# A change to a kernel

A Trainium2 kernel in raw Bass. Each change is traced through the code before it is run; then its result is given, and at the end why.

## The inputs

The reference program's inputs, by name, type and shape:

~~~text
x: float32 [6250, 256]
src: int32 [200000]
dst: int32 [200000]
L0_gnn_Wv: float32 [256, 256]
L0_gnn_bv: float32 [256]
L0_gnn_wq: float32 [256]
L0_gnn_bq: float32 []
L0_gnn_wk: float32 [256]
L0_gnn_bk: float32 []
L1_gnn_W1: float32 [256, 256]
L1_gnn_W2: float32 [256, 256]
L1_gnn_b: float32 [256]
~~~

## The kernel

This version passes the check below. Parts that the changes do not touch are left out, as marked.

~~~python
import concourse.bass as bass
from concourse import mybir
from contextlib import ExitStack
N, D, E = 6250, 256, 200000
P = 125
NB = N // P
T = 34
TC = T // 2
WIN = T * 128
RMAX = -(-E // WIN)
TW = 264
ONE, QC, RS = D, D + 1, D
EC = E // P
SPL = 160
NS = E // SPL
HT = EC // NB
BIG = 1e28
NODST = 7000.0
UP = 1
# ... lines 20 to 27 stand in the diff
    tab0 = nc.dram_tensor("tab0", (N, TW), f32).ap()
    tab1 = nc.dram_tensor("tab1", (N, TW), f32).ap()
    x1d = nc.dram_tensor("x1d", (N, D), f32).ap()
    ctx = ExitStack()
    with ctx:
        def sb(name, shape, dt=f32):
            return ctx.enter_context(nc.sbuf_tensor(name, shape, dt))
        def pb(name, shape, dt=f32):
            return ctx.enter_context(nc.psum_tensor(name, shape, dt))
        def sem(name):
# ... lines 38 to 44 stand in the diff
        oh_lo = oh_lo_m[:].rearrange("p (t s) -> p t s", s=P)
        oh_hi = sb("oh_hi", [P, HT, NB], bf16)
        src_lo = sb("src_lo", [P, EC], u8)
        src_hi = sb("src_hi", [P, EC], u8)
        slot_i = sb("slot_i", [128, 128], i32)
        slot = sb("slot", [128, 128])
        slot_b = sb("slot_b", [128, 128], bf16)
# ... lines 52 to 58 stand in the diff
        first = sb("first", [128, RMAX + 1])
        later = sb("later", [128, RMAX + 1])
        rstep_i = sb("rstep_i", [1, RMAX + 1], i32)
        rstep = sb("rstep", [1, RMAX + 1])
        Wv_s = sb("Wv_s", [128, 2, D])
# ... lines 64 to 70 stand in the diff
        nmr = sb("nmr", [P, NB])
        rstd1 = sb("rstd1", [P, NB])
        nmr1 = sb("nmr1", [P, NB])
        kcol = sb("kcol", [P, NB])
        mcol = sb("mcol", [P, NB])
        outdeg = sb("outdeg", [P, NB])
        sod = sb("sod", [P, NB])
        rso = sb("rso", [P, NB])
        filled = sb("filled", [P, NB])
        stats = sb("stats", [P, NB, 6])
        hn = [sb(f"hn{h}", [P, D]) for h in range(2)]
        hT = [sb(f"hT{h}", [128, 4, P]) for h in range(2)]
        trow = [sb(f"trow{h}", [P, TW]) for h in range(2)]
        junk = sb("junk", [P, D])
        xt = [sb(f"xt{h}", [P, D]) for h in range(2)]
        x1t = [sb(f"x1t{h}", [P, D]) for h in range(2)]
# ... lines 87 to 95 stand in the diff
        chunk_f = sb("chunk_f", [NB + 1, SPL])
        chunk_i = sb("chunk_i", [NB + 1, 1], u32)
        st_row = sb("st_row", [1, NB + 1])
        gap = sb("gap", [1, NB])
        rnd_f = sb("rnd_f", [1, RMAX + 4])
        rnd = sb("rnd", [1, 1], i32)
# ... lines 102 to 105 left out
        dsts = wts[0][0:P, :, :].rearrange("p a b -> p (a b)")[:, EC:2 * EC].bitcast(i32)
# ... lines 107 to 110 left out
        XH = NB // 2
        xs = [rows[h][0:P, :, :].rearrange("p a b -> p (a b)")[:, 0:XH * D]
              .rearrange("p (t d) -> p t d", d=D) for h in range(2)]
        ps_q = pb("ps_q", [128, 512])
        ps_k = pb("ps_k", [128, 512])
        ps_m = pb("ps_m", [128, 512])
        ps_h = pb("ps_h", [128, 512])
        ps_a = [pb(f"ps_a{h}", [128, 512]) for h in range(2)]
        ps_t = pb("ps_t", [128, 4, 128])
        ps_o = pb("ps_o", [128, 512])
        ps_tt = [ps_t[:], ps_o[:].rearrange("p (c n) -> p c n", n=128)]
        names = """edges_in consts_in x_in0 x_in1 xhalf iotas dve_iota pairs_made pairs_out pads_made split_made
# ... lines 123 to 139 stand in the diff
            return col.unsqueeze(1).to_broadcast([col.shape[0], n, w])
        def over_slots(col, n, w):
            return col.unsqueeze(2).to_broadcast([col.shape[0], n, w])
        def settle(eng):
            eng.sem_inc(S["settled"], 1)
# ... lines 145 to 148 left out
        def _(sp):
# ... lines 150 to 152 left out
            for h in range(2):
                sp.dma_start(xs[h], xv[:, h * XH:(h + 1) * XH, :]).then_inc(S[f"x_in{h}"], 16)
            sp.wait_ge(S["split_made"], 1)
            sp.dma_start(splits.rearrange("(p s) -> p s", p=P), spl_s[:]).then_inc(S["split_out"], 16)
            sp.wait_ge(S["split_out"], 16)
            sp.dma_start(spl_b, splits.unsqueeze(0).to_broadcast([NB + 1, NS])).then_inc(S["split_in"], 16)
            sp.wait_ge(S["pairs_made"], 1)
# ... lines 160 to 165 stand in the diff
            sp.dma_start(st_row[:], startd.unsqueeze(0)).then_inc(S["start_in"], 16)
            sp.wait_ge(S["pairs_out"], 32)
            sp.wait_ge(S["windows_made"], 1)
            sp.dma_start(wind, win).then_inc(S["windows_out"], 16)
            with sp.Fori(0, XH) as p:
                for h in range(2):
                    sp.wait_ge(S["h_row"], UP + 2 * p + h + 1)
                    sp.dma_start(tab0[bass.ds((2 * p + h) * P, P), :], trow[h][:]).then_inc(S["pre_tab"], 16)
# ... lines 174 to 189 stand in the diff
            sp.wait_ge(S["f_out0"], 16 + KR * 16)
            sp.wait_ge(S["f_out1"], 16 + KR * 16)
            sp.wait_ge(S["rs_made"], 1)
            with nc.allow_non_contiguous_dma(reason="one column of the table"):
                sp.dma_start(tab1.rearrange("(t p) c -> p t c", p=P)[:, :, RS:RS + 1], rso[:].unsqueeze(2)) \
                    .then_inc(S["rs_out"], 16)
            with sp.Fori(0, R) as r:
# ... lines 197 to 210 stand in the diff
            nc.gpsimd.iota(slot_i[:], [[1, 128]], base=0, channel_multiplier=0).then_inc(S["iotas"], 1)
# ... lines 212 to 218 stand in the diff
            nc.gpsimd.memset(first[:, 1:RMAX + 1], 0.0).then_inc(S["iotas"], 1)
            nc.gpsimd.memset(outdeg[:], 0.0).then_inc(S["iotas"], 1)
            nc.gpsimd.memset(mcol[:], -1e30).then_inc(S["iotas"], 1)
            for h in range(2):
                nc.gpsimd.memset(trow[h][:, D:TW], 0.0).then_inc(S["pool_c"], 1)
                pool.wait_ge(S["pool_c"], h + 1)
                nc.gpsimd.memset(trow[h][:, ONE:ONE + 1], 1.0).then_inc(S["iotas"], 1)
            nc.gpsimd.memset(padi[:, :, 0:1], 0).then_inc(S["pool_c"], 1)
# ... lines 227 to 233 stand in the diff
            nc.gpsimd.tensor_scalar(tmp_hi, tmp_hi, -0.5, None, ALU.add).then_inc(S["pool_c"], 1)
            pool.wait_ge(S["pool_c"], 6)
            nc.gpsimd.tensor_scalar(tmp_hi, tmp_hi, MAGIC, None, ALU.add).then_inc(S["pool_c"], 1)
            pool.wait_ge(S["pool_c"], 7)
            nc.gpsimd.tensor_scalar(tmp_hi, tmp_hi, -MAGIC, None, ALU.add).then_inc(S["pool_c"], 1)
            pool.wait_ge(S["pool_c"], 8)
            nc.gpsimd.tensor_copy(src_hi[:], tmp_hi).then_inc(S["lohi"], 1)
            nc.gpsimd.tensor_scalar(tmp_lo, tmp_hi, -float(P), None, ALU.mult).then_inc(S["lohi"], 1)
# ... lines 242 to 247 left out
            R = rounds(pool)
# ... lines 249 to 266 left out
        def _(dve):
            V = nc.vector
            made = [0, 0]
            def own(ins):
                made[0] += 1
                ins.then_inc(S["dve_c"], 1)
                dve.wait_ge(S["dve_c"], made[1] + made[0])
            dve.wait_ge(S["edges_in"], 32)
# ... lines 275 to 281 stand in the diff
            own(V.tensor_copy(base[:], base_i[:]))
            own(V.tensor_copy(rstep[:], rstep_i[:]))
            V.tensor_scalar(ident[:], slot[:], part[:, 0:1], None, ALU.is_equal).then_inc(S["dve_iota"], 1)
            own(V.tensor_scalar(thr[:], part[:], float(P), None, ALU.mult))
# ... lines 286 to 291 left out
            for h in range(2):
                dve.wait_ge(S[f"x_in{h}"], 16)
                for t in range(XH):
                    last = V.bn_stats(stats[:, h * XH + t, :], xs[h][:, t, :])
# ... lines 296 to 311 left out
            V.tensor_tensor(src_lo[:], tmp_lo, srcs, ALU.add).then_inc(S["lohi"], 1)
# ... lines 313 to 316 left out
            own(V.tensor_scalar(win, win, float(E), None, ALU.min))
            own(V.tensor_tensor(gap[:], st_row[:, 1:NB + 1], st_row[:, 0:NB], ALU.subtract))
            own(V.tensor_reduce(rnd_f[:, 0:1], gap[:], AX.X, ALU.max))
            own(V.tensor_scalar(rnd_f[:, 2:2 + RMAX], rstep[:, 0:RMAX], rnd_f[:, 0:1], None, ALU.is_lt))
            own(V.tensor_reduce(rnd_f[:, 1:2], rnd_f[:, 2:2 + RMAX], AX.X, ALU.add))
            V.tensor_scalar(rnd[:], rnd_f[:, 1:2], 1.0, None, ALU.max).then_inc(S["windows_made"], 1)
# ... lines 323 to 329 stand in the diff
                    made[1] = start + (2 * p + h) * n_own
                    t = 2 * p + h
                    dve.wait_ge(S["h_ps"], t + 1)
                    if h == 0:
                        dve.wait_ge(S["pre_tab"], 16 + 32 * p)
                    own(V.tensor_tensor(trow[h][:, 0:D], ps_a[h][0:P, 0:D], bv_s[:], ALU.add))
                    own(V.tensor_tensor_reduce(out=junk[:], in0=trow[h][:, 0:D], in1=wq_s[:], scale=1.0, scalar=0.0,
# ... lines 337 to 441 stand in the diff
                    k = j + R * XH
                    for h in range(2):
                        i, b = 2 * j + h, 2 * p + h
                        col = bass.ds(b, 1)
                        made[0], made[1] = 0, start0 + n_pre + i * n_own
# ... lines 447 to 453 left out
                        dve.wait_ge(S[f"used{h}1"], UP + k)
                        own(V.tensor_tensor(w[:], over_tiles(slot[:, 0:P], T, P), over_slots(ndl[h][:], T, P), ALU.is_equal))
                        for c in range(2):
                            part_ = w[:, c * TC:(c + 1) * TC, :]
                            dve.wait_ge(S[f"got{h}{c}"], TC * 16 * (k + 1))
                            V.tensor_tensor(part_, part_,
# ... lines 460 to 468 stand in the diff
                        V.scalar_tensor_tensor(out=F[h][:], in0=av, scalar=rso[:, col], in1=F[h][:],
                                               op0=ALU.mult, op1=ALU.mult).then_inc(S["up_made"], 1)
                        dve.wait_ge(S["o_ps"], i + 1)
                        dve.wait_ge(S[f"y_out{h}"], 16 + 16 * j)
                        own(V.scalar_tensor_tensor(out=y[h][:], in0=ps_o[0:P, 0:D], scalar=filled[:, col], in1=b1_s[:],
                                                   op0=ALU.mult, op1=ALU.add))
                        dve.sem_inc(S["o_read"], 1)
# ... lines 476 to 488 left out
        def _(act):
            A = nc.scalar
            for w_s, w_d in ((Wv_s, Wv), (W1_s, W1), (W2_s, W2)):
                act.dma_start(w_s[:], w_d.rearrange("(c p) n -> p c n", p=128)).then_inc(S["consts_in"], 16)
            for r_s, r_d in ((bv_s, bv), (wq_s, wq), (wk_s, wk), (b1_s, b1)):
                act.dma_start(r_s[:], r_d.unsqueeze(0).to_broadcast([P, D])).then_inc(S["consts_in"], 16)
            for c, s_d in enumerate((bq, bk)):
                act.dma_start(bqk[:, c:c + 1], s_d.unsqueeze(0).to_broadcast([P, 1])).then_inc(S["consts_in"], 16)
            for n, name in enumerate(stores):
                act.dma_start(primed[:, n:n + 1], bq.unsqueeze(0)).then_inc(S[name], 16)
# ... lines 499 to 541 stand in the diff
                with act.Fori(0, XH) as p:
                    j = r * XH + p
                    for h in range(2):
                        i, b = 2 * j + h, 2 * p + h
                        col = bass.ds(b, 1)
                        act.wait_ge(S[f"x1_in{h}"], 16 * (j + 1))
                        act.wait_ge(S["upT_made"], UP + i)
                        A.activation(F[h][:], xt[h][:], ACT.Relu, bias=nmr1[:, col],
# ... lines 550 to 555 stand in the diff
                        act.dma_start(out[bass.ds(b * P, P), :], y[h][:]).then_inc(S[f"y_out{h}"], 16)
        @block.tensor
        def _(pe):
            TE = nc.tensor
            for name in counters:
# ... lines 561 to 582 stand in the diff
                for c in range(2):
                    pe.wait_ge(S[f"w_made{h}{c}"], UP + k + 1)
                    for t in range(c * TC, (c + 1) * TC):
                        last = TE.matmul(ps_a[h][0:P, 0:width], wts[h][:, t, :], rows[h][:, t, 0:width],
                                         start=(t == 0), stop=(t == T - 1))
                    last.then_inc(S[f"used{h}{c}"], 1)
            with pe.Fori(0, R) as r:
                with pe.Fori(0, XH) as p:
# ... lines 591 to 603 stand in the diff
                        for t in range(HT):
                            last = TE.matmul(ps_h[0:P, 0:NB], oh_lo[:, t, :], oh_hi[:, t, :], start=(t == 0), stop=(t == HT - 1))
                        last.then_inc(S["hist_ps"], 1)
            with pe.Fori(0, R) as r:
                with pe.Fori(0, XH) as p:
# ... lines 609 to 644 left out
~~~

## The check

Each version is built for the chip and then run in the instruction-level simulator with its race detector on. The run must end, and the outputs must be finite and agree with the reference within bounds. A version can fail by a data race, a semaphore race, a deadlock, NaN or inf, wrong values, a read of memory that it has not written, or a refusal by the build. The simulator fills memory that was never written with NaN and refuses most reads of bytes that still belong to an earlier tile.

## Change 1, to the kernel above

~~~diff
--- before.py
+++ after.py
@@ -20,8 +20,11 @@
 MAGIC = 12582912.0
 def gnn(nc, x, src, dst, Wv, bv, wq, bq, wk, bk, W1, W2, b1, out):
     f32, bf16, i32, u32, u8 = mybir.dt.float32, mybir.dt.bfloat16, mybir.dt.int32, mybir.dt.uint32, mybir.dt.uint8
+    i16 = mybir.dt.int16
     ALU, ACT, AX = mybir.AluOpType, mybir.ActivationFunctionType, mybir.AxisListType
     edges = nc.dram_tensor("edges", (E + WIN, 2), i32).ap()
+    dst16 = nc.dram_tensor("dst16", (E + WIN,), i16).ap()
+    accd = nc.dram_tensor("accd", (N, D + 1), f32).ap()
     splits = nc.dram_tensor("splits", (NS,), f32).ap()
     startd = nc.dram_tensor("startd", (NB + 1,), f32).ap()
     wind = nc.dram_tensor("wind", (1, RMAX * NB), i32).ap()
@@ -38,7 +41,17 @@
             return ctx.enter_context(nc.semaphore(name))
         rows = [sb(f"rows{h}", [128, T, TW]) for h in range(2)]
         wts = [sb(f"wts{h}", [128, T, P]) for h in range(2)]
-        acc = sb("acc", [P, NB, D + 1])
+        acc_old = [sb(f"acc_old{h}", [P, D + 1]) for h in range(2)]
+        acc_new = [sb(f"acc_new{h}", [P, D + 1]) for h in range(2)]
+        dT = [sb(f"dT{h}", [P, WIN], i16) for h in range(2)]
+        node_i = sb("node_i", [P, NB], i32)
+        node = sb("node", [P, NB])
+        k3 = sb("k3", [P, NB, 3], bf16)
+        k_rest = sb("k_rest", [P, NB])
+        m3 = sb("m3", [P, 3], bf16)
+        ew = [sb(f"ew{h}", [128, 6, T]) for h in range(2)]
+        d16 = sb("d16", [P, EC], i16)
+        pad16 = sb("pad16", [128, T], i16)
         edge = [sb(f"edge{h}", [128, T, 2], i32) for h in range(2)]
         ndl = [sb(f"ndl{h}", [128, T]) for h in range(2)]
         oh_lo_m = sb("oh_lo_m", [P, HT * P], bf16)
@@ -52,7 +65,6 @@
         part_i = sb("part_i", [128, 1], i32)
         part = sb("part", [128, 1])
         ident = sb("ident", [128, 128])
-        ones = sb("ones", [128, 128])
         base_i = sb("base_i", [128, NB], i32)
         base = sb("base", [128, NB])
         thr = sb("thr", [128, 1])
@@ -64,7 +76,7 @@
         W1_s = sb("W1_s", [128, 2, D])
         W2_s = sb("W2_s", [128, 2, D])
         bv_s, wq_s, wk_s, b1_s = (sb(n, [P, D]) for n in ("bv_s", "wq_s", "wk_s", "b1_s"))
-        primed = sb("primed", [1, 8])
+        primed = sb("primed", [1, 12])
         bqk = sb("bqk", [P, 2])
         mv = sb("mv", [P, NB, 2])
         rstd = sb("rstd", [P, NB])
@@ -87,9 +99,10 @@
         U, F = x1t, hn
         y = [sb(f"y{h}", [P, D]) for h in range(2)]
         qm = sb("qm", [128, 3, P])
-        dk = sb("dk", [P, P])
-        dm = sb("dm", [P, P])
-        sm = sb("sm", [P, 12])
+        sc = sb("sc", [P, 8])
+        corr = [sb(f"corr{h}", [P, 2]) for h in range(2)]
+        sf = sb("sf", [P, 6])
+        sm = sb("sm", [P, 4])
         spl_s = sb("spl_s", [P, EC // SPL])
         cnt = sb("cnt", [NB + 1, 6])
         chunk = sb("chunk", [NB + 1, SPL], i32)
@@ -123,17 +136,17 @@
             split_out split_in chunk_at chunk_in start_made start_out start_in windows_made windows_out lohi
             pre_std pre_rstd pre_scaled hn_made hn_T hT_made h_ps h_row pre_tab
             edge_in0 edge_in1 ndl_made0 ndl_made1 sq_made0 sq_made1 got00 got01 got10 got11
-            used00 used01 used10 used11 half_max qT_made dk_made dm_made kb_made mb_made
-            e_made0 e_made1 w_made00 w_made01 w_made10 w_made11 corr_in corr_made acc_made0 acc_made1
+            used00 used01 used10 used11 half_max qT_made m3_made ke_made me_made ohT_made dst16_out zero_out dT_in0 dT_in1 acc_in0 acc_in1 acc_out0 acc_out1 acc_made0 acc_made1 lw_made w_read k3_made dve_f
+            e_made0 e_made1 w_made00 w_made01 w_made10 w_made11 corr_in corr_made
             oh_made hist_ps hist_made x_in_l0 x_in_l1 x1_made0 x1_made1 std1_in std1_made
             scaled1 f_made0 f_made1 f_out0 f_out1 x1_out0 x1_out1 deg_made sod_made rs_made rs_out
             eq_made x1_in0 x1_in1 f2_made0 f2_made1 up_made upT_made upT_copied o_ps o_read ss_made norm_made
             y_out0 y_out1 y_made0 y_made1 settled dve_c pool_c""".split()
         S = {n: sem(n) for n in names}
         counters = """used00 used01 used10 used11 ndl_made0 ndl_made1 x1_made0 x1_made1 f_made0 f_made1
-            hist_ps hist_made e_made0 e_made1 y_made0 y_made1 upT_made upT_copied o_read hT_made h_row
-            w_made00 w_made01 w_made10 w_made11""".split()
-        stores = "x1_out0 x1_out1 f_out0 f_out1 y_out0 y_out1 pre_tab".split()
+            hist_ps hist_made y_made0 y_made1 upT_made upT_copied o_read hT_made h_row
+            w_made00 w_made01 w_made10 w_made11 acc_made0 acc_made1 me_made""".split()
+        stores = "x1_out0 x1_out1 f_out0 f_out1 y_out0 y_out1 pre_tab acc_out0 acc_out1".split()
         def flat(t):
             return t.rearrange("p a b -> p (a b)")
         def over_tiles(col, n, w):
@@ -160,6 +173,11 @@
             sp.dma_start(edges[0:E, :].rearrange("(p e) c -> p e c", p=P), pairs).then_inc(S["pairs_out"], 16)
             sp.wait_ge(S["pads_made"], 1)
             sp.dma_start(edges[E:E + WIN, :].rearrange("(p e) c -> p e c", p=128), padi[:]).then_inc(S["pairs_out"], 16)
+            sp.wait_ge(S["split_made"], 2)
+            sp.dma_start(dst16[0:E].rearrange("(p e) -> p e", p=P), d16[:]).then_inc(S["dst16_out"], 16)
+            sp.dma_start(dst16[E:E + WIN].rearrange("(p e) -> p e", p=128), pad16[:]).then_inc(S["dst16_out"], 16)
+            sp.dma_start(accd.rearrange("(t p) c -> p t c", p=P), over_tiles(acc_new[0][:], NB, D + 1)) \
+                .then_inc(S["zero_out"], 16)
             sp.wait_ge(S["start_made"], 1)
             sp.dma_start(startd.unsqueeze(1), cnt[:, 4:5]).then_inc(S["start_out"], 16)
             sp.wait_ge(S["start_out"], 16)
@@ -174,16 +192,29 @@
             sp.wait_ge(S["windows_out"], 16)
             R = rounds(sp)
             sp.wait_ge(S["pre_tab"], 16 + 16 * NB)
+            sp.wait_ge(S["dst16_out"], 32)
+            sp.wait_ge(S["zero_out"], 16)
+            def window(r, b, k, h):
+                e0 = sp.value_load(wind[0:1, bass.ds(r * NB + b, 1)], min_val=0, max_val=E)
+                sp.wait_ge(S[f"w_made{h}1"], UP + k)
+                sp.dma_start(edge[h][:], edges[bass.ds(e0, WIN), :].rearrange("(p e) c -> p e c", p=128)) \
+                    .then_inc(S[f"edge_in{h}"], 16)
+                return e0
+            def sums_so_far(b, k, h):
+                sp.wait_ge(S[f"acc_made{h}"], UP + k)
+                settle(sp)
+                sp.wait_ge(S[f"acc_out{h}"], 16 + 16 * k)
+                sp.dma_start(acc_old[h][:], accd[bass.ds(b * P, P), :]).then_inc(S[f"acc_in{h}"], 16)
             with sp.Fori(0, R) as r:
                 with sp.Fori(0, XH) as p:
                     k = r * XH + p
                     for h in range(2):
-                        e0 = sp.value_load(wind[0:1, bass.ds(r * NB + 2 * p + h, 1)], min_val=0, max_val=E)
-                        sp.wait_ge(S[f"w_made{h}1"], UP + k)
-                        sp.dma_start(edge[h][:], edges[bass.ds(e0, WIN), :].rearrange("(p e) c -> p e c", p=128)) \
-                            .then_inc(S[f"edge_in{h}"], 16)
+                        e0 = window(r, 2 * p + h, k, h)
+                        sp.dma_start(dT[h][:], dst16[bass.ds(e0, WIN)].unsqueeze(0).to_broadcast([P, WIN])) \
+                            .then_inc(S[f"dT_in{h}"], 16)
                         sp.wait_ge(S[f"x1_made{h}"], UP + k)
                         sp.dma_start(xt[h][:], x[bass.ds((2 * p + h) * P, P), :]).then_inc(S[f"x_in_l{h}"], 16)
+                        sums_so_far(2 * p + h, k, h)
             KR = R * XH
             for h in range(2):
                 sp.wait_ge(S[f"x1_out{h}"], 16 + KR * 16)
@@ -197,14 +228,13 @@
                 with sp.Fori(0, XH) as p:
                     k = r * XH + p + KR
                     for h in range(2):
-                        e0 = sp.value_load(wind[0:1, bass.ds(r * NB + 2 * p + h, 1)], min_val=0, max_val=E)
-                        sp.wait_ge(S[f"w_made{h}1"], UP + k)
-                        sp.dma_start(edge[h][:], edges[bass.ds(e0, WIN), :].rearrange("(p e) c -> p e c", p=128)) \
-                            .then_inc(S[f"edge_in{h}"], 16)
+                        window(r, 2 * p + h, k, h)
                         sp.wait_ge(S[f"y_made{h}"], UP + r * XH + p)
                         sp.dma_start(xt[h][:], x1d[bass.ds((2 * p + h) * P, P), :]).then_inc(S[f"x1_in{h}"], 16)
+                        sums_so_far(2 * p + h, k, h)
             for h in range(2):
                 sp.wait_ge(S[f"y_out{h}"], 16 + KR * 16)
+                sp.wait_ge(S[f"acc_out{h}"], 16 + 2 * KR * 16)
             settle(sp)
         @block.gpsimd
         def _(pool):
@@ -212,7 +242,8 @@
             nc.gpsimd.iota(part_i[:], [[0, 1]], base=0, channel_multiplier=1).then_inc(S["iotas"], 1)
             nc.gpsimd.iota(base_i[:], [[P, NB]], base=0, channel_multiplier=0).then_inc(S["iotas"], 1)
             nc.gpsimd.iota(rstep_i[:], [[WIN, RMAX + 1]], base=0, channel_multiplier=0).then_inc(S["iotas"], 1)
-            nc.gpsimd.memset(ones[:], 1.0).then_inc(S["iotas"], 1)
+            nc.gpsimd.memset(acc_new[0][:], 0.0).then_inc(S["iotas"], 1)
+            nc.gpsimd.iota(node_i[:], [[P, NB]], base=0, channel_multiplier=1).then_inc(S["iotas"], 1)
             nc.gpsimd.memset(later[:, 0:1], 0.0).then_inc(S["iotas"], 1)
             nc.gpsimd.memset(later[:, 1:RMAX + 1], 1.0).then_inc(S["iotas"], 1)
             nc.gpsimd.memset(first[:, 0:1], 1.0).then_inc(S["iotas"], 1)
@@ -227,7 +258,7 @@
             nc.gpsimd.memset(padi[:, :, 1:2].bitcast(f32), NODST).then_inc(S["pool_c"], 1)
             pool.wait_ge(S["pool_c"], 4)
             pool.sem_inc(S["pads_made"], 1)
-            nc.gpsimd.memset(acc[:], 0.0).then_inc(S["iotas"], 1)
+            nc.gpsimd.memset(pad16[:], NODST).then_inc(S["iotas"], 1)
             pool.wait_ge(S["edges_in"], 32)
             nc.gpsimd.tensor_scalar(tmp_hi, srcs, 0.5, 1.0 / P, ALU.add, ALU.mult).then_inc(S["pool_c"], 1)
             pool.wait_ge(S["pool_c"], 5)
@@ -275,7 +306,9 @@
             own(V.tensor_copy(pairs[:, :, 1:2].bitcast(f32), dsts.unsqueeze(2)))
             V.tensor_copy(spl_s[:], pairs[:, 0:EC:SPL, 1:2].bitcast(f32).rearrange("p e c -> p (e c)")).then_inc(S["split_made"], 1)
             V.tensor_copy(pairs[:, :, 0:1], srcs.unsqueeze(2)).then_inc(S["pairs_made"], 1)
-            dve.wait_ge(S["iotas"], 14)
+            dve.wait_ge(S["iotas"], 15)
+            V.tensor_copy(d16[:], dsts).then_inc(S["split_made"], 1)
+            own(V.tensor_copy(node[:], node_i[:]))
             own(V.tensor_copy(slot[:], slot_i[:]))
             own(V.tensor_copy(slot_b[:], slot_i[:]))
             own(V.tensor_copy(part[:], part_i[:]))
@@ -323,7 +356,7 @@
             dve.wait_ge(S["consts_in"], 9 * 16)
             made[1], start = made[0], made[0]
             made[0] = 0
-            n_own = 3
+            n_own = 4
             with dve.Fori(0, XH) as p:
                 for h in range(2):
                     made[0] = 0
@@ -337,105 +370,134 @@
                                                op0=ALU.mult, op1=ALU.add, accum_out=sm[:, 0:1]))
                     own(V.tensor_tensor_reduce(out=junk[:], in0=trow[h][:, 0:D], in1=wk_s[:], scale=1.0, scalar=0.0,
                                                op0=ALU.mult, op1=ALU.add, accum_out=sm[:, 1:2]))
-                    V.tensor_scalar(kcol[:, bass.ds(t, 1)], sm[:, 1:2], bqk[:, 1:2], None, ALU.add)
                     V.tensor_scalar(trow[h][:, QC:QC + 1], sm[:, 0:1], bqk[:, 0:1], None, ALU.add).then_inc(S["h_row"], 1)
+                    own(V.tensor_scalar(kcol[:, bass.ds(t, 1)], sm[:, 1:2], bqk[:, 1:2], None, ALU.add))
                     assert made[0] == n_own
             dve.wait_ge(S["lohi"], 3)
+            made[0], made[1] = 0, start + NB * n_own
+            dve.wait_ge(S["h_row"], UP + NB)
+            own(V.tensor_copy(k3[:, :, 0], kcol[:]))
+            own(V.tensor_tensor(k_rest[:], kcol[:], k3[:, :, 0], ALU.subtract))
+            own(V.tensor_copy(k3[:, :, 1], k_rest[:]))
+            own(V.tensor_tensor(k_rest[:], k_rest[:], k3[:, :, 1], ALU.subtract))
+            V.tensor_copy(k3[:, :, 2], k_rest[:]).then_inc(S["k3_made"], 1)
             R = rounds(dve)
-            start += NB * n_own
-            n_own = 19
+            start += NB * n_own + 4
+            n_own, n_fin = 17, 7
+            finished = [0, 0]
+            def own_f(ins):
+                finished[0] += 1
+                ins.then_inc(S["dve_f"], 1)
+                dve.wait_ge(S["dve_f"], finished[1] + finished[0])
+            def weigh(b, k, h):
+                i, col = 2 * k + h, bass.ds(b, 1)
+                made[0], made[1] = 0, start + i * n_own
+                w, e = wts[h], ew[h]
+                q = rows[h][:, :, QC:QC + 1].rearrange("p t c -> p (t c)")
+                dve.wait_ge(S[f"edge_in{h}"], 16 * (k + 1))
+                V.tensor_scalar(ndl[h][:].unsqueeze(2), edge[h][:, :, 1:2].bitcast(f32), -1.0, base[:, col],
+                                ALU.mult, ALU.add).then_inc(S[f"ndl_made{h}"], 1)
+                dve.wait_ge(S[f"dT_in{h}"], 16 * (k + 1))
+                V.tensor_scalar(dT[h][:].bitcast(bf16), dT[h][:], node[:, col], None, ALU.is_equal) \
+                    .then_inc(S["ohT_made"], 1)
+                for c in range(2):
+                    part_ = w[:, c * TC:(c + 1) * TC, :]
+                    if c == 0:
+                        dve.wait_ge(S[f"sq_made{h}"], k + 1)
+                    dve.wait_ge(S[f"got{h}{c}"], TC * 16 * (k + 1))
+                    own(V.scalar_tensor_tensor(
+                        out=part_, in0=part_, scalar=-BIG,
+                        in1=rows[h][:, c * TC:(c + 1) * TC, QC:QC + 1].to_broadcast([128, TC, P]),
+                        op0=ALU.mult, op1=ALU.add))
+                    own(V.tensor_reduce(qm[:, c, :], part_.rearrange("p t s -> p s t"), AX.X, ALU.max))
+                V.tensor_tensor(qm[:, 2, :], qm[:, 0, :], qm[:, 1, :], ALU.max).then_inc(S["half_max"], 1)
+                dve.wait_ge(S["ke_made"], i + 1)
+                own(V.tensor_reduce(e[:, 0, :], ps_k[:, 0:3 * T].rearrange("p (t c) -> p t c", c=3), AX.X, ALU.add))
+                own(V.tensor_tensor(e[:, 1, :], e[:, 0, :], q, ALU.add))
+                own(V.scalar_tensor_tensor(out=e[:, 2, :], in0=e[:, 1, :], scalar=0.2, in1=e[:, 1, :],
+                                           op0=ALU.mult, op1=ALU.max))
+                own(V.tensor_tensor(e[:, 3, :], e[:, 2, :], q, ALU.subtract))
+                dve.wait_ge(S["qT_made"], i + 1)
+                own(V.tensor_reduce(sc[:, 0:1], ps_q[0:P, 0:128], AX.X, ALU.max))
+                own(V.tensor_tensor(sc[:, 1:2], sc[:, 0:1], kcol[:, col], ALU.add))
+                own(V.scalar_tensor_tensor(out=sc[:, 2:3], in0=sc[:, 1:2], scalar=0.2, in1=sc[:, 1:2],
+                                           op0=ALU.mult, op1=ALU.max))
+                own(V.tensor_tensor(sc[:, 3:4], sc[:, 2:3], mcol[:, col], ALU.max))
+                own(V.tensor_copy(m3[:, 0:1], sc[:, 3:4]))
+                own(V.tensor_tensor(sc[:, 4:5], sc[:, 3:4], m3[:, 0:1], ALU.subtract))
+                own(V.tensor_copy(m3[:, 1:2], sc[:, 4:5]))
+                own(V.tensor_tensor(sc[:, 5:6], sc[:, 4:5], m3[:, 1:2], ALU.subtract))
+                V.tensor_copy(m3[:, 2:3], sc[:, 5:6]).then_inc(S["m3_made"], 1)
+                V.tensor_tensor(corr[h][:, 0:1], mcol[:, col], sc[:, 3:4], ALU.subtract).then_inc(S["corr_in"], 1)
+                dve.wait_ge(S["corr_in"], i + 1)
+                own(V.tensor_tensor(mcol[:, col], sc[:, 3:4], sc[:, 3:4], ALU.max))
+                dve.wait_ge(S["me_made"], UP + i + 1)
+                V.tensor_reduce(e[:, 4, :], ps_m[:, 0:3 * T].rearrange("p (t c) -> p t c", c=3), AX.X, ALU.add) \
+                    .then_inc(S["w_read"], 1)
+                dve.wait_ge(S["w_read"], i + 1)
+                V.tensor_tensor(e[:, 5, :], e[:, 3, :], e[:, 4, :], ALU.subtract).then_inc(S["lw_made"], 1)
+                dve.wait_ge(S["hist_ps"], UP + i)
+                cols = bass.ds(b * HT, HT)
+                V.tensor_tensor(oh_lo, over_tiles(slot_b[0:P, 0:P], HT, P),
+                                over_slots(src_lo[:, cols], HT, P), ALU.is_equal).then_inc(S["oh_made"], 1)
+                V.tensor_tensor(oh_hi[:], over_tiles(slot_b[0:P, 0:NB], HT, NB),
+                                over_slots(src_hi[:, cols], HT, NB), ALU.is_equal).then_inc(S["oh_made"], 1)
+                assert made[0] == n_own, made[0]
+            def finish(r, b, k, h):
+                i, col = 2 * k + h, bass.ds(b, 1)
+                finished[0], finished[1] = 0, i * n_fin
+                dve.wait_ge(S["corr_made"], i + 1)
+                dve.wait_ge(S[f"used{h}1"], UP + k + 1)
+                dve.wait_ge(S[f"acc_in{h}"], 16 * (k + 1))
+                dve.wait_ge(S[f"acc_out{h}"], 16 + 16 * k)
+                V.scalar_tensor_tensor(out=acc_new[h][:], in0=acc_old[h][:], scalar=corr[h][:, 1:2],
+                                       in1=ps_a[h][0:P, 0:D + 1], op0=ALU.mult, op1=ALU.add) \
+                    .then_inc(S[f"acc_made{h}"], 1)
+                dve.wait_ge(S[f"acc_made{h}"], UP + k + 1)
+                own_f(V.tensor_scalar(sf[:, 0:1], acc_new[h][:, D:D + 1], 1e-30, None, ALU.max))
+                own_f(V.tensor_scalar(filled[:, col], acc_new[h][:, D:D + 1], 0.0, None, ALU.is_gt))
+                own_f(V.reciprocal(sf[:, 1:2], sf[:, 0:1]))
+                dve.wait_ge(S[f"x_in_l{h}"], 16 * (k + 1))
+                dve.wait_ge(S[f"x1_out{h}"], 16 + 16 * k)
+                dve.wait_ge(S[f"f_made{h}"], UP + k)
+                own_f(V.scalar_tensor_tensor(out=x1t[h][:], in0=acc_new[h][:, 0:D], scalar=sf[:, 1:2],
+                                             in1=xt[h][:], op0=ALU.mult, op1=ALU.add))
+                dve.sem_inc(S[f"x1_made{h}"], 1)
+                own_f(V.bn_stats(stats[:, 0, :], x1t[h][:]))
+                settle(dve)
+                own_f(V.bn_aggr(mv[:, 0, :], stats[:, 0, :]))
+                V.tensor_scalar(sf[:, 2:3], mv[:, 0, 1:2], 1e-5, None, ALU.add).then_inc(S["std1_in"], 1)
+                dve.wait_ge(S["hist_ps"], UP + i + 1)
+                V.scalar_tensor_tensor(out=outdeg[:], in0=ps_h[0:P, 0:NB], scalar=first[0:P, bass.ds(r, 1)],
+                                       in1=outdeg[:], op0=ALU.mult, op1=ALU.add).then_inc(S["hist_made"], 1)
+                dve.wait_ge(S["hist_made"], UP + i + 1)
+                dve.wait_ge(S["std1_made"], i + 1)
+                own_f(V.reciprocal(rstd1[:, col], sf[:, 3:4]))
+                V.scalar_tensor_tensor(out=nmr1[:, col], in0=mv[:, 0, 0:1], scalar=-1.0, in1=rstd1[:, col],
+                                       op0=ALU.mult, op1=ALU.mult).then_inc(S["scaled1"], 1)
+                dve.wait_ge(S["scaled1"], i + 1)
+                assert finished[0] == n_fin, finished[0]
             with dve.Fori(0, R) as r:
-                with dve.Fori(0, XH) as p:
+                weigh(0, r * XH, 0)
+                with dve.Fori(0, XH - 1) as p:
                     k = r * XH + p
-                    for h in range(2):
-                        i, b = 2 * k + h, 2 * p + h
-                        col = bass.ds(b, 1)
-                        made[0], made[1] = 0, start + i * n_own
-                        w = wts[h]
-                        dve.wait_ge(S[f"edge_in{h}"], 16 * (k + 1))
-                        V.tensor_scalar(ndl[h][:].unsqueeze(2), edge[h][:, :, 1:2].bitcast(f32), -1.0, base[:, col],
-                                        ALU.mult, ALU.add).then_inc(S[f"ndl_made{h}"], 1)
-                        V.tensor_scalar(dk[:], ident[0:P, 0:P], kcol[:, col], None, ALU.mult).then_inc(S["dk_made"], 1)
-                        for c in range(2):
-                            part_ = w[:, c * TC:(c + 1) * TC, :]
-                            if c == 0:
-                                dve.wait_ge(S[f"sq_made{h}"], k + 1)
-                            dve.wait_ge(S[f"got{h}{c}"], TC * 16 * (k + 1))
-                            own(V.scalar_tensor_tensor(
-                                out=part_, in0=part_, scalar=-BIG,
-                                in1=rows[h][:, c * TC:(c + 1) * TC, QC:QC + 1].to_broadcast([128, TC, P]),
-                                op0=ALU.mult, op1=ALU.add))
-                            own(V.tensor_reduce(qm[:, c, :], part_.rearrange("p t s -> p s t"), AX.X, ALU.max))
-                        V.tensor_tensor(qm[:, 2, :], qm[:, 0, :], qm[:, 1, :], ALU.max).then_inc(S["half_max"], 1)
-                        dve.wait_ge(S["qT_made"], i + 1)
-                        own(V.tensor_reduce(sm[:, 2:3], ps_q[0:P, 0:128], AX.X, ALU.max))
-                        own(V.tensor_tensor(sm[:, 3:4], sm[:, 2:3], kcol[:, col], ALU.add))
-                        own(V.scalar_tensor_tensor(out=sm[:, 4:5], in0=sm[:, 3:4], scalar=0.2, in1=sm[:, 3:4],
-                                                   op0=ALU.mult, op1=ALU.max))
-                        own(V.tensor_tensor(sm[:, 5:6], sm[:, 4:5], mcol[:, col], ALU.max))
-                        V.tensor_scalar(dm[:], ident[0:P, 0:P], sm[:, 5:6], None, ALU.mult).then_inc(S["dm_made"], 1)
-                        V.tensor_tensor(sm[:, 6:7], mcol[:, col], sm[:, 5:6], ALU.subtract).then_inc(S["corr_in"], 1)
-                        dve.wait_ge(S["corr_in"], i + 1)
-                        own(V.tensor_tensor(mcol[:, col], sm[:, 5:6], sm[:, 5:6], ALU.max))
-                        dve.wait_ge(S["kb_made"], i + 1)
-                        for c in range(2):
-                            part_ = w[:, c * TC:(c + 1) * TC, :]
-                            own(V.tensor_tensor(part_, part_, over_tiles(ps_k[:, 0:P], TC, P), ALU.add))
-                            own(V.scalar_tensor_tensor(out=part_, in0=part_, scalar=0.2, in1=part_,
-                                                       op0=ALU.mult, op1=ALU.max))
-                            if c == 0:
-                                dve.wait_ge(S["mb_made"], i + 1)
-                            V.tensor_tensor(part_, part_, over_tiles(ps_m[:, 0:P], TC, P),
-                                            ALU.subtract).then_inc(S[f"e_made{c}"], 1)
-                        dve.wait_ge(S["hist_ps"], UP + i)
-                        cols = bass.ds(b * HT, HT)
-                        V.tensor_tensor(oh_lo, over_tiles(slot_b[0:P, 0:P], HT, P),
-                                        over_slots(src_lo[:, cols], HT, P), ALU.is_equal).then_inc(S["oh_made"], 1)
-                        V.tensor_tensor(oh_hi[:], over_tiles(slot_b[0:P, 0:NB], HT, NB),
-                                        over_slots(src_hi[:, cols], HT, NB), ALU.is_equal).then_inc(S["oh_made"], 1)
-                        dve.wait_ge(S["corr_made"], i + 1)
-                        dve.wait_ge(S[f"used{h}1"], UP + k + 1)
-                        own(V.scalar_tensor_tensor(out=acc[:, col, :].rearrange("p a d -> p (a d)"),
-                                                   in0=acc[:, col, :].rearrange("p a d -> p (a d)"),
-                                                   scalar=sm[:, 7:8], in1=ps_a[h][0:P, 0:D + 1],
-                                                   op0=ALU.mult, op1=ALU.add))
-                        own(V.tensor_scalar(sm[:, 8:9], acc[:, col, D:D + 1].rearrange("p a d -> p (a d)"), 1e-30, None, ALU.max))
-                        own(V.reciprocal(sm[:, 8:9], sm[:, 8:9]))
-                        dve.wait_ge(S[f"x_in_l{h}"], 16 * (k + 1))
-                        dve.wait_ge(S[f"x1_out{h}"], 16 + 16 * k)
-                        dve.wait_ge(S[f"f_made{h}"], UP + k)
-                        made[0] += 1
-                        V.scalar_tensor_tensor(out=x1t[h][:], in0=acc[:, col, 0:D].rearrange("p a d -> p (a d)"),
-                                               scalar=sm[:, 8:9], in1=xt[h][:],
-                                               op0=ALU.mult, op1=ALU.add).then_inc(S["dve_c"], 1)
-                        dve.wait_ge(S["dve_c"], made[1] + made[0])
-                        dve.sem_inc(S[f"x1_made{h}"], 1)
-                        made[0] += 1
-                        V.bn_stats(stats[:, 0, :], x1t[h][:]).then_inc(S["dve_c"], 1)
-                        dve.wait_ge(S["dve_c"], made[1] + made[0])
-                        settle(dve)
-                        own(V.bn_aggr(mv[:, 0, :], stats[:, 0, :]))
-                        V.tensor_scalar(sm[:, 9:10], mv[:, 0, 1:2], 1e-5, None, ALU.add).then_inc(S["std1_in"], 1)
-                        dve.wait_ge(S["std1_made"], i + 1)
-                        V.reciprocal(rstd1[:, col], sm[:, 10:11]).then_inc(S["scaled1"], 1)
-                        dve.wait_ge(S["scaled1"], 2 * i + 1)
-                        V.scalar_tensor_tensor(out=nmr1[:, col], in0=mv[:, 0, 0:1], scalar=-1.0, in1=rstd1[:, col],
-                                               op0=ALU.mult, op1=ALU.mult).then_inc(S["scaled1"], 1)
-                        dve.wait_ge(S["hist_ps"], UP + i + 1)
-                        V.scalar_tensor_tensor(out=outdeg[:], in0=ps_h[0:P, 0:NB], scalar=first[0:P, bass.ds(r, 1)],
-                                               in1=outdeg[:], op0=ALU.mult, op1=ALU.add).then_inc(S["hist_made"], 1)
-                        assert made[0] == n_own, made[0]
+                    weigh(2 * p + 1, k, 1)
+                    finish(r, 2 * p, k, 0)
+                    weigh(2 * p + 2, k + 1, 0)
+                    finish(r, 2 * p + 1, k, 1)
+                weigh(NB - 1, r * XH + XH - 1, 1)
+                finish(r, NB - 2, r * XH + XH - 1, 0)
+                finish(r, NB - 1, r * XH + XH - 1, 1)
             steps0 = R * NB
             dve.wait_ge(S["hist_made"], UP + steps0)
             start0 = start + steps0 * n_own
             made[0], made[1] = 0, start0
             V.tensor_scalar(outdeg[:], outdeg[:], 1.0, None, ALU.max).then_inc(S["deg_made"], 1)
-            own(V.tensor_scalar(filled[:].unsqueeze(2), acc[:, :, D:D + 1], 0.0, None, ALU.is_gt))
             dve.wait_ge(S["sod_made"], 1)
             V.reciprocal(rso[:], sod[:]).then_inc(S["rs_made"], 1)
             dve.wait_ge(S["rs_made"], 1)
             n_pre = made[0]
-            n_own = 8
+            n_own = 7
             with dve.Fori(0, R) as r:
                 with dve.Fori(0, XH) as p:
                     j = r * XH + p
@@ -460,9 +522,13 @@
                                             rows[h][:, c * TC:(c + 1) * TC, RS:RS + 1].to_broadcast([128, TC, P]),
                                             ALU.mult).then_inc(S[f"w_made{h}{c}"], 1)
                         dve.wait_ge(S[f"used{h}1"], UP + k + 1)
-                        av = acc[:, col, 0:D].rearrange("p a d -> p (a d)")
-                        own(V.scalar_tensor_tensor(out=av, in0=av, scalar=later[0:P, bass.ds(r, 1)],
-                                                   in1=ps_a[h][0:P, 0:D], op0=ALU.mult, op1=ALU.add))
+                        av = acc_new[h][:, 0:D]
+                        dve.wait_ge(S[f"acc_in{h}"], 16 * (k + 1))
+                        dve.wait_ge(S[f"acc_out{h}"], 16 + 16 * k)
+                        V.scalar_tensor_tensor(out=av, in0=acc_old[h][:, 0:D], scalar=later[0:P, bass.ds(r, 1)],
+                                               in1=ps_a[h][0:P, 0:D], op0=ALU.mult, op1=ALU.add) \
+                            .then_inc(S[f"acc_made{h}"], 1)
+                        dve.wait_ge(S[f"acc_made{h}"], UP + k + 1)
                         dve.wait_ge(S[f"f2_made{h}"], j + 1)
                         V.scalar_tensor_tensor(out=U[h][:], in0=av, scalar=rso[:, col], in1=F[h][:],
                                                op0=ALU.mult, op1=ALU.add).then_inc(S["up_made"], 1)
@@ -499,43 +565,59 @@
             act.wait_ge(S["pre_std"], 1)
             A.activation(rstd[:], nmr[:], ACT.Sqrt).then_inc(S["pre_rstd"], 1)
             act.wait_ge(S["pre_scaled"], 1)
-            for t in range(NB):
-                h = t % 2
+            def normalized(t):
                 if t >= 2:
                     act.wait_ge(S["hn_T"], t - 1)
-                A.activation(hn[h][:], xs[t // XH][:, t % XH, :], ACT.Relu, bias=nmr[:, t:t + 1],
+                A.activation(hn[t % 2][:], xs[t // XH][:, t % XH, :], ACT.Relu, bias=nmr[:, t:t + 1],
                              scale=rstd[:, t:t + 1]).then_inc(S["hn_made"], 1)
+            normalized(0)
+            for t in range(NB):
+                if t + 1 < NB:
+                    normalized(t + 1)
                 act.wait_ge(S["hn_T"], t + 1)
-                A.activation(hT[h][:, 0:2, :], ps_tt[h][:, 0:2, 0:P], ACT.Copy).then_inc(S["hT_made"], 1)
+                if t >= 2:
+                    act.wait_ge(S["h_ps"], t - 1)
+                A.activation(hT[t % 2][:, 0:2, :], ps_tt[t % 2][:, 0:2, 0:P], ACT.Copy).then_inc(S["hT_made"], 1)
             act.wait_ge(S["windows_out"], 16)
             R = rounds(act)
+            def weights(b, k, h):
+                i = 2 * k + h
+                act.wait_ge(S[f"ndl_made{h}"], UP + k + 1)
+                act.wait_ge(S[f"used{h}1"], UP + k)
+                for t in range(T):
+                    last = A.activation(wts[h][:, t, :], slot[:, 0:P], ACT.Square, bias=ndl[h][:, t:t + 1])
+                last.then_inc(S[f"sq_made{h}"], 1)
+                act.wait_ge(S["corr_in"], i + 1)
+                A.activation(corr[h][:, 1:2], corr[h][:, 0:1], ACT.Exp).then_inc(S["corr_made"], 1)
+                act.wait_ge(S["lw_made"], i + 1)
+                for t in range(T):
+                    last = A.activation(wts[h][:, t, :], wts[h][:, t, :], ACT.Exp, bias=ew[h][:, 5, t:t + 1])
+                    if t % TC == TC - 1:
+                        last.then_inc(S[f"w_made{h}{t // TC}"], 1)
+            def normalize(b, k, h):
+                i, col = 2 * k + h, bass.ds(b, 1)
+                act.wait_ge(S["std1_in"], i + 1)
+                A.activation(sf[:, 3:4], sf[:, 2:3], ACT.Sqrt).then_inc(S["std1_made"], 1)
+                act.wait_ge(S["scaled1"], i + 1)
+                act.wait_ge(S[f"f_out{h}"], 16 + 16 * k)
+                A.activation(trow[h][:, 0:D], x1t[h][:], ACT.Relu, bias=nmr1[:, col],
+                             scale=rstd1[:, col]).then_inc(S[f"f_made{h}"], 1)
+                rows_of = bass.ds(b * P, P)
+                act.dma_start(accd[rows_of, :], acc_new[h][:]).then_inc(S[f"acc_out{h}"], 16)
+                act.dma_start(x1d[rows_of, :], x1t[h][:]).then_inc(S[f"x1_out{h}"], 16)
+                act.wait_ge(S[f"f_made{h}"], UP + k + 1)
+                act.dma_start(tab1[rows_of, :], trow[h][:]).then_inc(S[f"f_out{h}"], 16)
             with act.Fori(0, R) as r:
-                with act.Fori(0, XH) as p:
+                weights(0, r * XH, 0)
+                with act.Fori(0, XH - 1) as p:
                     k = r * XH + p
-                    for h in range(2):
-                        i, b = 2 * k + h, 2 * p + h
-                        col = bass.ds(b, 1)
-                        act.wait_ge(S[f"ndl_made{h}"], UP + k + 1)
-                        act.wait_ge(S[f"used{h}1"], UP + k)
-                        for t in range(T):
-                            last = A.activation(wts[h][:, t, :], slot[:, 0:P], ACT.Square, bias=ndl[h][:, t:t + 1])
-                        last.then_inc(S[f"sq_made{h}"], 1)
-                        act.wait_ge(S["corr_in"], i + 1)
-                        A.activation(sm[:, 7:8], sm[:, 6:7], ACT.Exp).then_inc(S["corr_made"], 1)
-                        for c in range(2):
-                            act.wait_ge(S[f"e_made{c}"], UP + i + 1)
-                            part_ = wts[h][:, c * TC:(c + 1) * TC, :]
-                            A.activation(part_, part_, ACT.Exp).then_inc(S[f"w_made{h}{c}"], 1)
-                        act.wait_ge(S["std1_in"], i + 1)
-                        A.activation(sm[:, 10:11], sm[:, 9:10], ACT.Sqrt).then_inc(S["std1_made"], 1)
-                        act.wait_ge(S["scaled1"], 2 * i + 2)
-                        act.wait_ge(S[f"f_out{h}"], 16 + 16 * k)
-                        A.activation(trow[h][:, 0:D], x1t[h][:], ACT.Relu, bias=nmr1[:, col],
-                                     scale=rstd1[:, col]).then_inc(S[f"f_made{h}"], 1)
-                        rows_of = bass.ds(b * P, P)
-                        act.dma_start(x1d[rows_of, :], x1t[h][:]).then_inc(S[f"x1_out{h}"], 16)
-                        act.wait_ge(S[f"f_made{h}"], UP + k + 1)
-                        act.dma_start(tab1[rows_of, :], trow[h][:]).then_inc(S[f"f_out{h}"], 16)
+                    weights(2 * p + 1, k, 1)
+                    normalize(2 * p, k, 0)
+                    weights(2 * p + 2, k + 1, 0)
+                    normalize(2 * p + 1, k, 1)
+                weights(NB - 1, r * XH + XH - 1, 1)
+                normalize(NB - 2, r * XH + XH - 1, 0)
+                normalize(NB - 1, r * XH + XH - 1, 1)
             act.wait_ge(S["deg_made"], 1)
             A.activation(sod[:], outdeg[:], ACT.Sqrt).then_inc(S["sod_made"], 1)
             with act.Fori(0, R) as r:
@@ -550,6 +632,8 @@
                                      scale=rstd1[:, col]).then_inc(S[f"f2_made{h}"], 1)
                         act.wait_ge(S["upT_made"], UP + i + 1)
                         A.activation(hT[h][:], ps_t[:, :, 0:P], ACT.Copy).then_inc(S["upT_copied"], 1)
+                        act.wait_ge(S[f"acc_made{h}"], UP + j + R * XH + 1)
+                        act.dma_start(accd[bass.ds(b * P, P), :], acc_new[h][:]).then_inc(S[f"acc_out{h}"], 16)
                         act.wait_ge(S["ss_made"], i + 1)
                         A.activation(sm[:, 2:3], sm[:, 0:1], ACT.Sqrt).then_inc(S["norm_made"], 1)
                         act.wait_ge(S[f"y_made{h}"], UP + j + 1)
@@ -561,22 +645,29 @@
                 pe.sem_inc(S[name], UP)
             pe.wait_ge(S["dve_iota"], 1)
             pe.wait_ge(S["consts_in"], 9 * 16)
-            with pe.Fori(0, XH) as p:
-                for h in range(2):
-                    t = 2 * p + h
-                    pe.wait_ge(S["hn_made"], t + 1)
-                    if h == 0:
-                        pe.wait_ge(S["hT_made"], UP + 2 * p)
-                    for c in range(2):
-                        last = TE.transpose(ps_tt[h][:, c, 0:P], hn[h][:, c * 128:(c + 1) * 128], ident[0:P, 0:P])
-                    last.then_inc(S["hn_T"], 1)
-                    pe.wait_ge(S["hT_made"], UP + t + 1)
-                    if h == 0:
-                        pe.wait_ge(S["h_row"], UP + 2 * p)
-                    for c in range(2):
-                        last = TE.matmul(ps_a[h][0:P, 0:D], hT[h][:, c, :], Wv_s[:, c, :], start=(c == 0), stop=(c == 1))
-                    last.then_inc(S["h_ps"], 1)
+            def turn(t, h, before):
+                pe.wait_ge(S["hn_made"], t + 1)
+                pe.wait_ge(S["hT_made"], before)
+                for c in range(2):
+                    last = TE.transpose(ps_tt[h][:, c, 0:P], hn[h][:, c * 128:(c + 1) * 128], ident[0:P, 0:P])
+                last.then_inc(S["hn_T"], 1)
+            def project(t, h, read):
+                pe.wait_ge(S["hT_made"], UP + t + 1)
+                pe.wait_ge(S["h_row"], read)
+                for c in range(2):
+                    last = TE.matmul(ps_a[h][0:P, 0:D], hT[h][:, c, :], Wv_s[:, c, :], start=(c == 0), stop=(c == 1))
+                last.then_inc(S["h_ps"], 1)
+            turn(0, 0, UP)
+            turn(1, 1, UP)
+            project(0, 0, UP)
+            with pe.Fori(0, XH - 1) as p:
+                turn(2 * p + 2, 0, UP + 2 * p + 1)
+                project(2 * p + 1, 1, 2 * p + UP)
+                turn(2 * p + 3, 1, UP + 2 * p + 2)
+                project(2 * p + 2, 0, 2 * p + 1 + UP)
+            project(NB - 1, 1, NB - 2 + UP)
             pe.wait_ge(S["windows_made"], 1)
+            pe.wait_ge(S["k3_made"], 1)
             pe.wait_ge(S["h_row"], UP + NB)
             R = rounds(pe)
             def sums(h, k, width):
@@ -591,13 +682,19 @@
                     k = r * XH + p
                     for h in range(2):
                         i = 2 * k + h
-                        pe.wait_ge(S["dk_made"], i + 1)
-                        pe.wait_ge(S["e_made1"], UP + i)
-                        TE.matmul(ps_k[:, 0:P], ones[0:P, :], dk[:], start=True, stop=True).then_inc(S["kb_made"], 1)
+                        one_hots = dT[h][:].bitcast(bf16).rearrange("s (e t) -> s t e", t=T)
+                        pe.wait_ge(S["ohT_made"], i + 1)
+                        pe.wait_ge(S["me_made"], UP + i)
+                        for t in range(T):
+                            last = TE.matmul(ps_k[:, 3 * t:3 * t + 3], one_hots[:, t, :], k3[:, bass.ds(2 * p + h, 1), :]
+                                             .rearrange("s a c -> s (a c)"), start=True, stop=True)
+                        last.then_inc(S["ke_made"], 1)
                         pe.wait_ge(S["half_max"], i + 1)
                         TE.transpose(ps_q[0:P, 0:128], qm[:, 2, :], ident[:]).then_inc(S["qT_made"], 1)
-                        pe.wait_ge(S["dm_made"], i + 1)
-                        TE.matmul(ps_m[:, 0:P], ones[0:P, :], dm[:], start=True, stop=True).then_inc(S["mb_made"], 1)
+                        pe.wait_ge(S["m3_made"], i + 1)
+                        for t in range(T):
+                            last = TE.matmul(ps_m[:, 3 * t:3 * t + 3], one_hots[:, t, :], m3[:], start=True, stop=True)
+                        last.then_inc(S["me_made"], 1)
                         sums(h, k, D + 1)
                         pe.wait_ge(S["oh_made"], 2 * i + 2)
                         pe.wait_ge(S["hist_made"], UP + i)
~~~

### Trace

1. Inventory, in diff order.
- DRAM `dst16`, `accd`.
- SBUF: `acc` becomes `acc_old`/`acc_new`. New are `dT`, `node_i`, `node`, `k3`, `k_rest`, `m3`, `ew`, `d16`, `pad16`, `sc`, `corr`, `sf`. `ones`, `dk`, `dm` go, and `sm` shrinks to 4 columns.
- Semaphore names and counters change.
- SP stores `dst16`, zeroes `accd`, and loads `dT` and `acc_old`.
- Pool memsets change.
- DVE gains `d16`, `node` and the `k3` split, and is reordered into `weigh`/`finish`.
- ACT is split into `weights`/`normalize`, with per-tile Exp.
- PE pipelines the prologue, and one-hot matmuls write `ps_k`/`ps_m`.
- Layer 2 accumulates through `accd`.

2. Space. `acc` frees 50·257·4 = 51,400 bytes per partition. `dT` adds 17,408, `acc_old`/`acc_new` 4,112, `d16` 3,200, `ew` 1,632, and the rest under 1,500. Usage falls.

3. Initial counts. `iotas`: four iotas, `acc_new[0]`, `node_i`, two `later`, two `first`, `outdeg`, `mcol`, two ONE columns and `pad16` make 15, matching `dve.wait_ge(S["iotas"], 15)`. `d16` follows that wait and raises `split_made` to 2. SP waits for 2, so it also sees `pad16` and the zeroed `acc_new[0]`. `dst16_out` reaches 32 and `zero_out` 16 before any window. Is the pad value harmful? 7000 fits int16 and exceeds node 6249, so pads match no node.

4. Prologue on PE. `turn(2p+2, 0, UP+2p+1)` reuses `ps_tt[0]` after tile 2p was copied. `project(2p+1, 1, 2p+UP)` waits for rows 0..2p-1, so `ps_a[1]` of tile 2p-1 has been read. At p=0 these are tiles 2, 1, 3, 2; at p=23 they are 48, 47, 49, 48; then `project(49)`. ACT writes `hn[t%2]` after `hn_T >= t-1` and `hT[t%2]` after `h_ps >= t-1`, which are tiles up to t-2.
Could ACT and PE block? ACT issues normalized(0), normalized(1), copy 0, normalized(2), copy 1. PE does turns 0 and 1, project 0, turn 2. Each wait is met by earlier work.

5. `kcol` and `k3`. `n_own = 4` covers the add, two reductions and `kcol`. The `k3` block adds four owns and `start += NB * n_own + 4` agrees. `k3_made` precedes PE's loop. `k3` and `m3` hold three bf16 pieces, so the fp32 sum of the three PSUM columns of a one-hot selection recovers nearly full precision.

6. Gather of k and m by matmul. `dT` is `[125, 4352]` and `"s (e t) -> s t e"` selects edge e·34+t, matching `edges` loaded as `(p e) c` with 34 per partition. Each matmul has K=125, M=128, N=3; 34 of them fill 102 fp32 columns of one bank, within the 512 limit. Does repeated `start=True` in one bank lose data? The Trainium skill's PSUM page says `first_mm` clears bits, not data, and no group here accumulates across instructions, so the values stand.
`dT` is compared in place: 2-byte int16 in, 2-byte bf16 out, identical addresses. The skill's warning is about partial overlap, which is absent here.

7. Reuse of `dT`, `ps_k`, `ps_m`. The new `dT[h]` load follows `w_made{h}1 >= UP+k`. That comes from ACT after `lw_made`, after DVE saw `me_made`, so PE has finished with the old one-hots. PE writes `ps_k` after `ohT_made >= i+1`, which DVE issues after the owned `e[:, 0]` read of step i-1. `ps_m` is written after `m3_made`, later than `w_read` of step i-1. No same-bank overlap appears.

8. Weights. With squared distance 0, `wts` holds q; Exp adds leaky(k+q) - q - m, giving exp(leaky - m). Elsewhere `wts` is at most about -1e28, at worst near -5e35, finite in fp32, so Exp gives 0. Nonmatching edges get k = m = 0, also finite. `w_made{h}0` hangs on the Exp of t=16 and `w_made{h}1` on t=33; the skill calls ScalarE's queue strict FIFO. `ew[h]` column 5 is rewritten only after `sq_made{h}` of the next same-half step, issued behind the Exps reading it.

9. Own counts. `weigh`: 4 for masks, 4 for `e`, 4 for the maximum, 4 for `m3`, 1 for `mcol` = 17. `finish`: `sf0`, `filled`, reciprocal, `x1t`, stats, aggregate, `rstd1` = 7. Both match, and `dve_f` is separate from `dve_c`.

10. Interleaving as a deadlock question. DVE runs weigh(0), weigh(1), finish(0), weigh(2), finish(1). ACT runs weights(0), weights(1), normalize(0), and so on.
weigh(1) waits `hist_ps >= UP+1`: PE needs `oh_made >= 2` and `hist_made >= UP`, both present. weigh(2) needs histogram 1, which needs `hist_made >= UP+1`, raised by finish(0) earlier. finish(0) needs `std1_made`, which ACT gives after weights(1); weights(1) needs only weigh(1). Generally, histogram i needs finish(i-1), which precedes weigh(i+1).
SP step i waits for the store of step i-2, issued by normalize(i-2) after weights(i-1); window(i-1) was issued already. At the tail, weigh(49), finish(48), finish(49) follow the same order. No cycle is found.

11. `accd` ordering. `acc_in{h}` at k follows `acc_out{h} >= 16 + 16k`, the priming plus k stores, so one store per half is ever in flight. `acc_new[h]` is overwritten behind the same count. `acc_made >= UP+k` protects `acc_old`. Could DVE's first increment stand in for PE's UP? That increment needs `acc_in{h}`, which SP issues after its own wait on UP. First use multiplies a zeroed row by exp(-1e30 - m) = 0, with no NaN.

12. `corr[h]`, `sf`, `sc`. The finish of step i runs after weigh(i+1), so a shared correction would be overwritten; `corr` is split by half, and weigh(i+2) follows finish(i). `sf` is used only by in-order finishes and their matching normalize. `scaled1` now rises once per step and both waits use i+1.

13. Layer 2. k starts at KR, `acc_made` and `acc_out` continue, and the final wait `16 + 2 * KR * 16` matches 2·KR stores per half. Losing one own gives 7, and removing the old `filled` gives `n_pre = 0`. `filled` retains its last-round value from `finish`. ACT stores before `ss_made`, after `acc_made`. Some `sm` uses are in omitted lines; printed uses fit four columns.

14. Forecast: a pass. The riskiest new access is the rewriting of `acc_new[h]` while its store to `accd` may run; `dve.wait_ge(S[f"acc_out{h}"], 16 + 16 * k)` closes it. Residual risk lies in the float memset into int16 and in omitted lines.

Verdict before the run: it passes the check (chance of passing: 80 in 100).

### Result

The version passed the check.

## Why change 1 passed

A near version failed with a data race:

~~~text
RaceCondition: Single-core race (core 0)
READ(kcol) without proper synchronization with prior op WRITE(kcol) which is DVE instruction #483, but this READ is only synchronized with DVE instructions through #482.
Prior Instruction I-1125 : DVE TensorScalarPtr out=[dt.float32@kcol_set:R[DVE_tmp_1123][[50, 125], [1, 1]]] in=[dt.float32@sm_set+1:[[4, 125], [1, 1]], dt.float32@bqk_set+1:[[2, 125], [1, 1]]] op0=AluOpType.add reverse0=False op1=AluOpType.bypass reverse1=False apply_transpose=False is_tensor_scalar_addr=False is_scalar_tensor_tensor=False is_tensor_tensor_scan=False negate_second_output=False 
[cut]
~~~

From that version to this one (the hunks that bear on the fault; 4 others are left out):

~~~diff
--- before.py
+++ after.py
@@ -357,5 +357,5 @@
             made[1], start = made[0], made[0]
             made[0] = 0
-            n_own = 3
+            n_own = 4
             with dve.Fori(0, XH) as p:
                 for h in range(2):
@@ -371,9 +371,10 @@
                     own(V.tensor_tensor_reduce(out=junk[:], in0=trow[h][:, 0:D], in1=wk_s[:], scale=1.0, scalar=0.0,
                                                op0=ALU.mult, op1=ALU.add, accum_out=sm[:, 1:2]))
-                    V.tensor_scalar(kcol[:, bass.ds(t, 1)], sm[:, 1:2], bqk[:, 1:2], None, ALU.add)
                     V.tensor_scalar(trow[h][:, QC:QC + 1], sm[:, 0:1], bqk[:, 0:1], None, ALU.add).then_inc(S["h_row"], 1)
+                    own(V.tensor_scalar(kcol[:, bass.ds(t, 1)], sm[:, 1:2], bqk[:, 1:2], None, ALU.add))
                     assert made[0] == n_own
             dve.wait_ge(S["lohi"], 3)
             made[0], made[1] = 0, start + NB * n_own
+            dve.wait_ge(S["h_row"], UP + NB)
             own(V.tensor_copy(k3[:, :, 0], kcol[:]))
             own(V.tensor_tensor(k_rest[:], kcol[:], k3[:, :, 0], ALU.subtract))
~~~

The likeliest break is the new read of `kcol` straight after the prologue loop: `own(V.tensor_copy(k3[:, :, 0], kcol[:]))`. One line keeps it ordered: `own(V.tensor_scalar(kcol[:, bass.ds(t, 1)], ...))`, counted by `n_own = 4`, whose wait covers the column's write. The added `dve.wait_ge(S["h_row"], UP + NB)` before the copy does not cover the last column, because `h_row` now rises on the instruction before that column's write.

In the near version the `kcol` write carried no increment, `n_own` was 3, and no `h_row` wait preceded the copy. The message says the write is DVE #483 (`TensorScalarPtr` from `sm` column 1 and `bqk` column 1, the `kcol` line) and the read is synchronized only through #482, likely the `wk_s` reduction. The reader is cut off; likely it is the first `k3` copy.

The rule, from the message, is that program order on DVE does not order a read after a write. The Trainium skill's VectorE page agrees: its DRAIN does not make a same-engine read-after-write safe.

The unowned line also stood in the kernel before the change. There the next DVE instruction raised `h_row`, SP waited on it before its `tab0` stores, then on `pre_tab` before the edge loads, and DVE waited on `edge_in` before reading `kcol`. The `k3` copy precedes that chain. The owned write without the `h_row` wait: not run.

On a chip. No chip run of this version is shown, and a pass in the simulator leaves that open.

The trace in hindsight. Step 5 came nearest: it counted `kcol` among the four owned operations and checked `start += NB * n_own + 4`. It did not ask what orders the `k3` copy after the last `kcol` write, nor mention the `h_row` wait, so the decisive hazard was closed only through the count. Step 14 named the `acc_new` rewrite as riskiest instead. The build and simulator pass settle step 14's doubt about the memset of `NODST` into int16 for this check. Step 13 rested partly on omitted uses of `sm`; the pass settles those for this check too.

To carry over. When a change adds a same-engine DVE read of a buffer just written there, find the increment on that write, or on a later compute instruction of the queue, and the wait before the read, or an explicit drain between the two; an older reader may have been protected by a longer chain the new one precedes.
